# A change to a kernel

A Trainium2 kernel in raw Bass. Each change is traced through the code before it is run; then its result is given, and at the end why.

## The inputs

From the reference program:

~~~python
kernel_name = 'mk_adj_ffn_d1_adj_r2_e9e28b'
~~~

The reference program's inputs, by name, type and shape:

~~~text
x: float32 [4096, 128]
adj: int32 [4096, 4096]
L0_gnn_weight: float32 [256, 128]
L0_gnn_bias: float32 [128]
L0_ffn_Wr: float32 [128, 8]
L0_ffn_br: float32 [8]
L0_ffn_W1: float32 [8, 128, 256]
L0_ffn_b1: float32 [8, 256]
L0_ffn_W2: float32 [8, 256, 128]
L0_ffn_b2: float32 [8, 128]
L0_ffn_gamma: float32 [128]
L0_ffn_beta: float32 [128]
~~~

## The kernel

This version passes the check below. Parts that the changes do not touch are left out, as marked.

~~~python
import math
from contextlib import ExitStack
import concourse.bass as bass
from concourse import mybir
from concourse.alu_op_type import AluOpType as ALU
F32 = mybir.dt.float32
F32R = mybir.dt.float32r
F16 = mybir.dt.float16
I32 = mybir.dt.int32
U32 = mybir.dt.uint32
ACT = mybir.ActivationFunctionType
AX = mybir.AxisListType
def gnn_moe_kernel(nc, x, adj, gnn_weight, gnn_bias, Wr, br, W1, b1, W2, b2, gamma, beta, out):
    P = 128
    Q, L = 4, 32
    N, D = x.shape
    E, _, F = W1.shape
    T = N // P
    QS = N // Q
    NB = T // 2
    BR = QS // NB
    SPLIT = 4096.0
    EPS = 1e-5
    CAPACITY = float(math.ceil(N * 1.25 / E))
    TOPK = 2
    NC = F // P
    HC = TOPK * NC
    TC = 4
    NF = T // TC
    FW = TC * P
    PEEL = 5
    with ExitStack() as ctx:
        def sb(name, shape, dt=F32):
            return ctx.enter_context(nc.sbuf_tensor(name, shape, dt))
        def sem(name):
            return ctx.enter_context(nc.semaphore(name))
        adj_raw = [sb(f"adj_raw{s}", [P, Q, 2, QS], I32) for s in range(2)]
        adj_pair = sb("adj_pair", [P, Q, QS, 2], F16)
        adj_t = [sb(f"adj_t{s}", [P, Q, L, 2 * L], F16) for s in range(2)]
        deg_part = [sb(f"deg_part{s}", [P, Q, 2]) for s in range(2)]
        deg_spread = [sb(f"deg_spread{s}", [P, 2, Q, L // 2, 2]) for s in range(2)]
        xs_parts = sb("xs_parts", [P, T, 2, D], F16)
        x_res = sb("x_res", [P, T, D])
# ... lines 44 to 49 left out
        b1_all = sb("b1_all", [P, E * NC])
        wg = sb("wg", [P, 2, D])
# ... lines 52 to 60 left out
        neg_half = sb("neg_half", [P, 8])
# ... lines 62 to 68 left out
        mv2 = [sb(f"mv2_{s}", [P, 2, 2]) for s in range(2)]
        var2 = sb("var2", [P, 2])
        rstd2 = [sb(f"rstd2_{s}", [P, 2]) for s in range(2)]
        rdeg = sb("rdeg", [P, 2])
        agg_sb = sb("agg_sb", [P, 2 * P])
        xs_t = sb("xs_t", [P, 2 * P])
        col_sum = sb("col_sum", [P, NB])
        route = sb("route", [P, 24, E])
        top_idx = sb("top_idx", [P, 8], U32)
        b1_sel = sb("b1_sel", [P, TOPK, NC])
# ... lines 79 to 84 left out
        w1_all = free[:, 0:E * F]
        w2_all = free[:, E * F:E * F + E * NC * D].rearrange("p (k d) -> p k d", k=E * NC)
        b2_all = free[:, E * F + E * NC * D:E * F + E * NC * D + E * D]
        free1 = adj_raw[1][:, :, :, :].rearrange("p k e s -> p (k e s)").bitcast(F32)
        def slots(n):
            return [free1[:, (n + s) * FW:(n + s + 1) * FW].rearrange("p (t d) -> p t d", t=TC) for s in range(2)]
# ... lines 91 to 95 left out
        bank = [ctx.enter_context(nc.psum_tensor(f"bank{i}", [P, 512], F32)) for i in range(8)]
        p_agg = [bank[0], bank[1]]
        p_xst, p_xnt, p_nb, p_self, p_deg = bank[2], bank[3], bank[4], bank[5], bank[6]
        p_logit = bank[7]
        x_in = sem("x_in")
        weights_in = sem("weights_in")
        eps_set = sem("eps_set")
        late_in = sem("late_in")
        xn2_kept = sem("xn2_kept")
        adj_in = [[sem(f"adj_in{s}_{e}") for e in range(2)] for s in range(2)]
        consts_done = sem("consts_done")
# ... lines 107 to 112 left out
        low_done = sem("low_done")
        cast_done = sem("cast_done")
        turned = sem("turned")
        spread_done = sem("spread_done")
        agg_done = sem("agg_done")
        xst_done = sem("xst_done")
        agg_copied = sem("agg_copied")
        proj_done = sem("proj_done")
        self_added = sem("self_added")
        x2_done = sem("x2_done")
        bn2_done = sem("bn2_done")
        stats2_done = sem("stats2_done")
# ... lines 125 to 128 left out
        xnt_copied = sem("xnt_copied")
        xn_lo_done = sem("xn_lo_done")
        w1_ready = sem("w1_ready")
        beta_added = sem("beta_added")
        chain = sem("chain")
        wr_scaled = sem("wr_scaled")
        b1_turned = sem("b1_turned")
# ... lines 136 to 138 left out
        sel_done = sem("sel_done")
# ... lines 140 to 150 left out
        stored = [sem(f"stored{s}") for s in range(2)]
        x_q = x.rearrange("(q b a) f -> q a b f", q=Q, b=T, a=L)
        out_q = out.rearrange("(q b a) f -> q a b f", q=Q, b=T, a=L)
        adj_v = adj.rearrange("(k n c e) (q s) -> n e q c k s", k=Q, n=NB, c=L, e=2, q=Q)
        block = ctx.enter_context(nc.Block())
        def live(b):
            return not isinstance(b, int) or 0 <= b < NB
        def load_adj(eng, b, s, e, q):
            eng.dma_start(adj_raw[s][32 * q:32 * q + 32, :, e, :], adj_v[b, e, q]).then_inc(adj_in[s][e], 16)
        @block.sync
        def _(sp):
            for q in range(2):
                sp.dma_start(x_res[32 * q:32 * q + 32, :, :], x_q[q]).then_inc(x_in, 16)
            for s in range(2):
                for e in range(2):
                    for q in range(2):
                        load_adj(sp, s, s, e, q)
            with sp.Fori(2, NB - 1, 2) as b0:
                for s in range(2):
                    b = b0 + s
                    for e in range(2):
                        sp.wait_ge(cast_done, 8 * b - 12 + 4 * e)
                        for q in range(2):
                            load_adj(sp, b, s, e, q)
            for f in range(NF):
                sp.wait_ge(result_done, TC * (f + 1))
                for q in range(Q):
                    sp.dma_start(out_q[q][:, TC * f:TC * f + TC, :], result[f % 2][32 * q:32 * q + 32, :, :])\
                      .then_inc(stored[f % 2], 16)
            for s in range(2):
                sp.wait_ge(stored[s], 16 * Q * NF // 2)
        @block.scalar
        def _(act):
            for q in range(2, Q):
                act.dma_start(x_res[32 * q:32 * q + 32, :, :], x_q[q]).then_inc(x_in, 16)
            for s in range(2):
                for e in range(2):
                    for q in range(2, Q):
                        load_adj(act, s, s, e, q)
            for g in range(4):
                act.wait_ge(norm1_done, 8 * (g + 1))
                act.activation(xs_parts[:, 8 * g:8 * g + 8, 0, :], xs[:, 8 * g:8 * g + 8, :], ACT.Copy)\
                   .then_inc(high_done, 1)
            def refill(g, s, e, q):
                if e == 0 and live(g + 1) and (not isinstance(g, int) or g >= 1):
                    act.wait_ge(cast_done, 8 * g)
                    load_adj(act, g + 1, 1 - s, 1, q)
                if e == 1 and live(g + 2):
                    act.wait_ge(cast_done, 8 * g + 4)
                    load_adj(act, g + 2, s, 0, q)
            def step(g, s):
                if live(g):
                    if not isinstance(g, int) or g >= 2:
                        act.wait_ge(spread_done, 2 * g - 2)
                    for e in range(2):
                        act.wait_ge(adj_in[s][e], 32 * (g - s) + 64)
                        for k in range(Q):
                            if e == 0 and (not isinstance(g, int) or g >= 1):
                                act.wait_ge(turned, 4 * g - 3 + k)
                            act.activation(adj_pair[:, k, :, e], adj_raw[s][:, k, e, :], ACT.Copy,
                                           accum_out=deg_part[s][:, k, e:e + 1]).then_inc(cast_done, 1)
                            if k < 2:
                                refill(g, s, e, 2 + k)
                if live(g - 4):
                    b = g - 4
                    act.wait_ge(xnt_done, b + 1)
                    act.activation(xn_hi[:, bass.ds(b * 2 * P, 2 * P)], p_xnt[:, 0:2 * P], ACT.Copy,
                                   accum_out=col_sum[:, bass.ds(b, 1)]).then_inc(xnt_copied, 1)
                if live(g - 1):
                    b = g - 1
                    if not isinstance(b, int) or b >= 1:
                        act.wait_ge(proj_done, b)
                    act.wait_ge(agg_done, b + 1)
                    act.activation(agg_sb[:, :].rearrange("p (h k a) -> p k h a", h=2, k=Q),
                                   p_agg[1 - s][:, 0:2 * P].rearrange("p (k h a) -> p k h a", k=Q, h=2), ACT.Copy)\
                       .then_inc(agg_copied, 1)
                    act.wait_ge(xst_done, b + 1)
                    act.activation(xs_t[:, :], p_xst[:, 0:2 * P], ACT.Copy).then_inc(agg_copied, 1)
            for g in range(PEEL):
                step(g, g % 2)
            with act.Fori(PEEL, NB - 4, 2) as g0:
                for j in range(2):
                    step(g0 + j, (PEEL + j) % 2)
# ... lines 234 to 236 left out
            act.activation(route[:, 2, :], route[:, 0, :], ACT.Exp, bias=route[:, 1, 0:1],
                           accum_out=route[:, 3, 0:1]).then_inc(exp_done, 1)
            act.wait_ge(exp_asked, 2)
            act.activation(route[:, 10, :], route[:, 8, :], ACT.Exp, bias=route[:, 9, 0:1],
                           accum_out=route[:, 11, 0:1]).then_inc(exp_done, 1)
            act.wait_ge(exp_asked, 3)
            act.activation(route[:, 15, 0:TOPK], route[:, 13, 0:TOPK], ACT.Exp, bias=route[:, 14, 0:1],
                           accum_out=route[:, 16, 0:1]).then_inc(exp_done, 1)
            act.wait_ge(sel_done, 1)
            def gelus(f, s):
                for k in range(HC):
                    act.wait_ge(hid_mm_done, HC * f + k + 1)
                    if k == 0 and (not isinstance(f, int) or f >= 2):
                        act.wait_ge(y_mm_done, TC * f - TC)
                    act.activation(hid[s][k], bank[k][:, :], ACT.Gelu, bias=b1_sel[:, k // NC, k % NC:k % NC + 1])\
                       .then_inc(gelu_done, 1)
# ... lines 253 to 258 left out
        def _(pool):
# ... lines 260 to 268 left out
            pool.memset(ident[:, :], 0.0).then_inc(pool_step, 1)
            pool.memset(neg_half[:, :], -0.5).then_inc(pool_step, 1)
            pool.memset(eps_const[:, :], EPS).then_inc(eps_set, 1)
            pool.memset(split_const[:, :], SPLIT).then_inc(consts_done, 1)
            pool.wait_ge(pool_step, 2)
            pool.affine_select(out=ident[:, :], in_=ident[:, :], compare_op=ALU.not_equal, fill=1.0, base=0,
                               pattern=[[-1, P]], channel_multiplier=1).then_inc(consts_done, 1)
            pool.wait_ge(consts_done, 2)
            pool.tensor_copy(ident16[:, :], ident[:, :]).then_inc(consts_done, 1)
            pool.tensor_tensor(lane_mask[:, :], ident[:, 0:L], ident[:, L:2 * L], ALU.add).then_inc(pool_step, 1)
            for q in range(2, Q):
                pool.wait_ge(pool_step, q + 1)
# ... lines 281 to 283 left out
            for g in range(4):
                r = rstd1[:, 8 * g:8 * g + 8]
                pool.wait_ge(stats1_done, 8 * (g + 1))
                pool.tensor_scalar(r, mv1[:, 8 * g:8 * g + 8, 1], EPS, None, ALU.add).then_inc(pool_step, 1)
                pool.wait_ge(pool_step, 5 + 3 * g + 1)
                pool.tensor_tensor(r, r, neg_half[:, 0:8], ALU.pow).then_inc(pool_step, 1)
                pool.wait_ge(pool_step, 5 + 3 * g + 2)
                pool.tensor_scalar(r, r, SPLIT, None, ALU.mult).then_inc(pool_step, 1)
                pool.wait_ge(pool_step, 5 + 3 * g + 3)
                pool.engine_nop().then_inc(rstd1_done, 1)
            def step(g, s):
                if live(g - 3):
                    b = g - 3
                    pool.wait_ge(stats2_done, 2 * b + 2)
                    pool.tensor_tensor(var2[:, :], mv2[1 - s][:, :, 1], eps_const[:, 0:2], ALU.add).then_inc(var2_done, 1)
                    pool.wait_ge(var2_done, b + 1)
                    pool.tensor_tensor(rstd2[1 - s][:, :], var2[:, :], neg_half[:, 0:2], ALU.pow)\
                        .then_inc(rstd2_done, 1)
                if live(g):
                    pool.wait_ge(cast_done, 8 * g + 8)
                    if not isinstance(g, int) or g >= 2:
                        pool.wait_ge(proj_done, g - 1)
                    for h in range(2):
                        pool.tensor_tensor(
                            deg_spread[s][:, h, :, :, :],
                            lane_mask[:, 16 * h:16 * h + 16].unsqueeze(1).unsqueeze(3).broadcast_to([P, Q, 16, 2]),
                            deg_part[s][:, :, :].unsqueeze(2).broadcast_to([P, Q, 16, 2]), ALU.mult)\
                            .then_inc(spread_done, 1)
                if live(g - 3):
                    pool.wait_ge(norm2_done, 2 * b + 2)
                    pool.tensor_copy(xs[:, bass.ds(2 * b, 2), :], xn_stage[1 - s][:, :, :]).then_inc(xn2_kept, 1)
                    pool.tensor_tensor(x_res[:, bass.ds(2 * b, 2), :], x2_stage[1 - s][:, :, :], beta_all[:, :].unsqueeze(1).broadcast_to([P, 2, D]), ALU.add)\
                        .then_inc(beta_added, 1)
            pool.wait_ge(weights_in, 16 * 7)
            pool.wait_ge(eps_set, 1)
            pool.wait_ge(low_done, 4)
            for g in range(PEEL):
                step(g, g % 2)
            with pool.Fori(PEEL, NB - 2, 2) as g0:
                for j in range(2):
                    step(g0 + j, (PEEL + j) % 2)
            step(NB - 1, 1)
            pool.wait_ge(cast_done, 8 * (NB - 1))
            pool.dma_start(w1_all.rearrange("d (e f) -> d e f", e=E), W1.rearrange("e d f -> d e f"))\
                .then_inc(late_in, 16)
            pool.dma_start(w2_all, W2.rearrange("e (c f) d -> f (e c) d", c=NC)).then_inc(late_in, 16)
            pool.dma_start(b2_all, b2.rearrange("e d -> (e d)").partition_broadcast(P)).then_inc(late_in, 16)
            for g in range(NB, NB + 3):
                step(g, g % 2)
            def skips(f, s):
                pool.tensor_tensor(skip[s], xs[:, bass.ds(TC * f, TC), :],
                                   b2_sel[:, :].unsqueeze(1).broadcast_to([P, TC, D]), ALU.add)\
                    .then_inc(skip_done, 1)
            def rstds(f, s):
                pool.wait_ge(stats3_done, TC * (f + 1))
                pool.tensor_tensor(var3[s][:, :], mv3[s][:, :, 1], eps_const[:, :], ALU.add).then_inc(var3_done, 1)
                pool.wait_ge(var3_done, f + 1)
                pool.tensor_tensor(rstd3[s][:, :], var3[s][:, :], neg_half[:, 0:TC], ALU.pow)\
                    .then_inc(rstd3_done, 1)
            pool.wait_ge(sel_done, 1)
            pool.wait_ge(xn2_kept, NB)
            skips(0, 0)
            skips(1, 1)
# ... lines 347 to 354 left out
        def _(dve):
            dve.wait_ge(x_in, 16 * Q)
            for b0 in range(0, T, 4):
                for b in range(b0, b0 + 4):
                    dve.bn_stats(bn6[:, b, :], x_res[:, b, :]).then_inc(bn1_done, 1)
                for b in range(b0, b0 + 4):
                    dve.wait_ge(bn1_done, b + 1)
                    dve.bn_aggr(mv1[:, b, :], bn6[:, b, :]).then_inc(stats1_done, 1)
            for g in range(4):
                dve.wait_ge(rstd1_done, g + 1)
                for b in range(8 * g, 8 * g + 8):
                    dve.tensor_scalar(xs[:, b, :], x_res[:, b, :], mv1[:, b, 0:1], rstd1[:, b:b + 1],
                                      ALU.subtract, ALU.mult).then_inc(norm1_done, 1)
            for g in range(4):
                dve.wait_ge(high_done, g + 1)
                dve.wait_ge(norm1_done, 8 * (g + 1))
                dve.tensor_tensor(xs_parts[:, 8 * g:8 * g + 8, 1, :], xs[:, 8 * g:8 * g + 8, :],
                                  xs_parts[:, 8 * g:8 * g + 8, 0, :], ALU.subtract).then_inc(low_done, 1)
            def turn(g, s, k):
                dve.wait_ge(cast_done, 8 * g + 5 + k)
                dve.transpose(adj_t[s][:, k, :, :].rearrange("p b r -> p (b r)").bitcast(U32),
                              adj_pair[:, k, :, :].rearrange("p s e -> p (s e)").bitcast(U32)).then_inc(turned, 1)
            def residual_and_stats(b, s):
                dve.wait_ge(proj_done, b + 1)
                if not isinstance(b, int) or b >= 2:
                    dve.wait_ge(beta_added, b - 1)
                dve.scalar_tensor_tensor(x2_stage[s][:, :, :], p_self[:, 0:2 * P].rearrange("p (h d) -> p h d", h=2),
                                         1.0 / SPLIT, x_res[:, bass.ds(2 * b, 2), :], ALU.mult, ALU.add).then_inc(self_added, 1)
                dve.reciprocal(rdeg[:, :], p_deg[:, 0:2]).then_inc(self_added, 1)
                dve.wait_ge(self_added, 2 * b + 2)
                for h in range(2):
                    xh = x2_stage[s][:, h, :]
                    dve.scalar_tensor_tensor(xh, p_nb[:, h * P:h * P + P], rdeg[:, h:h + 1], xh,
                                             ALU.mult, ALU.add).then_inc(x2_done, 1)
                dve.wait_ge(x2_done, 2 * b + 2)
                for h in range(2):
                    dve.bn_stats(bn6b[:, h, :], x2_stage[s][:, h, :]).then_inc(bn2_done, 1)
            def aggregate_stats(s):
                for h in range(2):
                    dve.bn_aggr(mv2[s][:, h, :], bn6b[:, h, :]).then_inc(stats2_done, 1)
            def normalise(b, s):
                dve.wait_ge(rstd2_done, b + 1)
                dve.wait_ge(stats2_done, 2 * b + 2)
                if not isinstance(b, int) or b >= 2:
                    dve.wait_ge(xnt_done, b - 1)
                    dve.wait_ge(xn2_kept, b - 1)
                for h in range(2):
                    dve.tensor_scalar(xn_stage[s][:, h, :],
                                      x2_stage[s][:, h, :],
                                      mv2[s][:, h, 0:1], rstd2[s][:, h:h + 1],
                                      ALU.subtract, ALU.mult).then_inc(norm2_done, 1)
            def low_part(b):
                dve.wait_ge(xnt_copied, b + 1)
                cols = bass.ds(b * 2 * P, 2 * P)
                dve.tensor_tensor(xn_lo[:, cols], p_xnt[:, 0:2 * P], xn_hi[:, cols].bitcast(F32), ALU.subtract)\
                   .then_inc(xn_lo_done, 1)
            def step(g, s):
                if live(g - 3):
                    dve.wait_ge(bn2_done, 2 * g - 4)
                if live(g):
                    if not isinstance(g, int) or g >= 2:
                        dve.wait_ge(agg_done, g - 1)
                    turn(g, s, 0)
                if live(g - 3):
                    aggregate_stats(1 - s)
                if live(g):
                    turn(g, s, 1)
                    turn(g, s, 2)
                if live(g - 3):
                    normalise(g - 3, 1 - s)
                if live(g):
                    turn(g, s, 3)
                if live(g - 2):
                    residual_and_stats(g - 2, s)
                if live(g - 4):
                    low_part(g - 4)
            for g in range(PEEL):
                step(g, g % 2)
            with dve.Fori(PEEL, NB - 2, 2) as g0:
                for j in range(2):
                    step(g0 + j, (PEEL + j) % 2)
# ... lines 436 to 438 left out
            def link(ins):
                links[0] += 1
                ins.then_inc(chain, 1)
                dve.wait_ge(chain, links[0])
            def row(i, n=E):
                return route[:, i, 0:n]
            dve.wait_ge(weights_in, 16 * 7)
            dve.wait_ge(b1_turned, 1)
            link(dve.tensor_copy(b1_all[:, :], p_logit[:, P:P + E * NC]))
            dve.wait_ge(xnt_copied, NB)
            link(dve.reduce_sum(row(20, 1), col_sum[:, :], AX.X))
            dve.tensor_scalar(row(21), wr[:, :], row(20, 1), 1.0 / (N * SPLIT), ALU.mult, ALU.mult).then_inc(wr_scaled, 1)
            dve.wait_ge(logits_done, 1)
            link(dve.tensor_tensor(row(0), p_logit[:, 0:E], br_all[:, :], ALU.add))
            link(dve.reduce_max(row(17, 1), row(0), AX.X))
            dve.tensor_scalar(row(1, 1), row(17, 1), -1.0, None, ALU.mult).then_inc(exp_asked, 1)
            dve.wait_ge(exp_done, 1)
            link(dve.reciprocal(row(4, 1), row(3, 1)))
# ... lines 457 to 461 left out
            link(dve.reduce_max(row(17, 1), row(8), AX.X))
            dve.tensor_scalar(row(9, 1), row(17, 1), -1.0, None, ALU.mult).then_inc(exp_asked, 1)
            dve.wait_ge(exp_done, 2)
            link(dve.reciprocal(row(4, 1), row(11, 1)))
            link(dve.tensor_scalar(row(12), row(10), row(4, 1), None, ALU.mult))
            link(dve.max(row(13), row(12)))
            link(dve.max_index(top_idx[:, :], row(13), row(12)))
            dve.tensor_scalar(row(14, 1), row(13, 1), -1.0, None, ALU.mult).then_inc(exp_asked, 1)
            chosen = [dve.value_load(top_idx[0:1, k:k + 1], min_val=0, max_val=E - 1) for k in range(TOPK)]
            dve.wait_ge(late_in, 48)
            for k in range(TOPK):
                dve.tensor_copy(w1_hi[:, k * F:k * F + F], w1_all[:, bass.ds(chosen[k] * F, F)]).then_inc(w1_ready, 1)
            for k in range(TOPK):
                dve.wait_ge(w1_ready, k + 1)
                dve.tensor_tensor(w1_lo[:, k * F:k * F + F], w1_all[:, bass.ds(chosen[k] * F, F)],
                                  w1_hi[:, k * F:k * F + F].bitcast(F32), ALU.subtract).then_inc(w1_ready, 1)
            for k in range(TOPK):
                dve.tensor_copy(b1_sel[:, k, :], b1_all[:, bass.ds(chosen[k] * NC, NC)])
            dve.wait_ge(exp_done, 3)
            link(dve.reciprocal(row(4, 1), row(16, 1)))
            link(dve.tensor_scalar(row(19, TOPK), row(15, TOPK), row(4, 1), None, ALU.mult))
            for k in range(TOPK):
                dve.tensor_scalar(w2_sel[:, NC * k:NC * k + NC, :], w2_all[:, bass.ds(chosen[k] * NC, NC), :],
# ... lines 485 to 487 left out
            dve.scalar_tensor_tensor(b2_sel[:, :], b2_all[:, bass.ds(chosen[1] * D, D)], route[:, 19, 1:2],
                                     b2_sel[:, :], ALU.mult, ALU.add).then_inc(sel_done, 1)
            def add_up(f, s):
                dve.wait_ge(y_mm_done, TC * f + TC)
                dve.wait_ge(skip_done, f + 1)
                dve.tensor_tensor(ysum[s], bank[4 + s][:, :].rearrange("p (t d) -> p t d", t=TC), skip[s],
                                  ALU.add).then_inc(ysum_done, 1)
                dve.wait_ge(ysum_done, f + 1)
                for t in range(TC):
                    dve.bn_stats(bn6c[s][:, t, :], ysum[s][:, t, :]).then_inc(bn3_done, 1)
            def centre(f, s):
                for t in range(TC):
                    dve.bn_aggr(mv3[s][:, t, :], bn6c[s][:, t, :]).then_inc(stats3_done, 1)
                dve.wait_ge(stats3_done, TC * f + TC)
                for t in range(TC):
                    dve.scalar_tensor_tensor(centred[s][:, t, :], ysum[s][:, t, :], mv3[s][:, t, 0:1],
                                             gamma_all[:, :], ALU.subtract, ALU.mult).then_inc(centred_done, 1)
            def emit(f, s):
                dve.wait_ge(rstd3_done, f + 1)
                dve.wait_ge(centred_done, TC * f + TC)
                if not isinstance(f, int) or f >= 2:
                    dve.wait_ge(stored[s], 8 * Q * (f - s))
                for t in range(TC):
                    dve.scalar_tensor_tensor(result[s][:, t, :], centred[s][:, t, :], rstd3[s][:, t:t + 1],
                                             x_res[:, bass.ds(TC * f + t, 1), :].rearrange("p o d -> p (o d)"),
                                             ALU.mult, ALU.add).then_inc(result_done, 1)
            def pipelined(f, s):
                add_up(f, s)
                dve.wait_ge(bn3_done, TC * f + TC)
                emit(f - 1, 1 - s)
                centre(f, s)
            dve.wait_ge(beta_added, NB)
            add_up(0, 0)
            dve.wait_ge(bn3_done, TC)
# ... lines 522 to 530 left out
        def _(pe):
            pe.wait_ge(weights_in, 16 * 7)
            pe.wait_ge(consts_done, 3)
            pe.transpose(p_logit[:, P:P + E * NC], b1_rows[:, :], ident[0:E * NC, 0:E * NC]).then_inc(b1_turned, 1)
            def aggregate(g, s):
                pe.wait_ge(turned, 4 * g + 4)
                if not isinstance(g, int) or g >= 2:
                    pe.wait_ge(agg_copied, 2 * g - 2)
                for b in range(T):
                    if isinstance(g, int) and g == 0 and b % 8 == 0:
                        pe.wait_ge(low_done, b // 8 + 1)
                    for part in range(2):
                        mm = pe.matmul(p_agg[s][:, 0:2 * P].rearrange("p (k r) -> p k r", k=Q), xs_parts[:, b, part, :],
                                       adj_t[s][:, :, b, :], start=(b == 0 and part == 0),
                                       stop=(b == T - 1 and part == 1))
                mm.then_inc(agg_done, 1)
                if not isinstance(g, int) or g >= 1:
                    pe.wait_ge(agg_copied, 2 * g)
                for h in range(2):
                    for part in range(2):
                        mm = pe.matmul(p_xst[:, h * P:h * P + P],
                                       xs_parts[:, bass.ds(2 * g + h, 1), part, :].rearrange("p o d -> p (o d)"),
                                       ident16[:, :], start=(part == 0), stop=(part == 1))
                mm.then_inc(xst_done, 1)
            def project(b):
                pe.wait_ge(agg_copied, 2 * b + 2)
                if not isinstance(b, int) or b >= 1:
                    pe.wait_ge(x2_done, 2 * b)
                for h in range(2):
                    pe.matmul(p_nb[:, h * P:h * P + P], agg_sb[:, h * P:h * P + P], wg[:, 0, :], start=True, stop=True)
                for h in range(2):
                    pe.matmul(p_self[:, h * P:h * P + P], xs_t[:, h * P:h * P + P], wg[:, 1, :],
                              start=True, stop=False)
                    pe.matmul(p_self[:, h * P:h * P + P], split_const[0:1, :], bg_row[0:1, :],
                              start=False, stop=True)
                pe.wait_ge(spread_done, 2 * b + 2)
            def counts(b, s):
                for h in range(2):
                    mm = pe.matmul(p_deg[:, h:h + 1], deg_spread[s][:, h, :, :, :].rearrange("p k a e -> p (k a e)"),
                                   split_const[:, 0:1], start=True, stop=True)
                mm.then_inc(proj_done, 1)
            def turn_xn(b, s):
                pe.wait_ge(norm2_done, 2 * b + 2)
                if not isinstance(b, int) or b >= 1:
                    pe.wait_ge(xn_lo_done, b)
                for h in range(2):
                    mm = pe.transpose(p_xnt[:, h * P:h * P + P], xn_stage[s][:, h, :], ident[:, :])
                mm.then_inc(xnt_done, 1)
            def step(g, s):
                if live(g):
                    aggregate(g, s)
                if live(g - 1):
                    project(g - 1)
                    counts(g - 1, 1 - s)
                if live(g - 3):
                    turn_xn(g - 3, 1 - s)
            for g in range(PEEL):
                step(g, g % 2)
            with pe.Fori(PEEL, NB - 2, 2) as g0:
                for j in range(2):
                    step(g0 + j, (PEEL + j) % 2)
            for g in range(NB - 1, NB + 3):
                step(g, g % 2)
            pe.wait_ge(wr_scaled, 1)
            pe.matmul(p_logit[:, 0:E], split_const[:, :], route[:, 21, :], start=True, stop=True).then_inc(logits_done, 1)
            pe.wait_ge(w1_ready, 2 * TOPK)
            pe.wait_ge(xn_lo_done, NB)
            def hidden(f):
                for k in range(HC):
                    if not isinstance(f, int) or f >= 1:
                        pe.wait_ge(gelu_done, HC * f - HC + k + 1)
                    ks, cols = slice(k * P, k * P + P), bass.ds(f * FW, FW)
                    pe.matmul(bank[k][:, :], w1_hi[:, ks], xn_hi[:, cols], start=True, stop=False)
                    pe.matmul(bank[k][:, :], w1_hi[:, ks], xn_lo[:, cols], start=False, stop=False)
                    pe.matmul(bank[k][:, :], w1_lo[:, ks], xn_hi[:, cols], start=False, stop=True)\
                        .then_inc(hid_mm_done, 1)
            def combine(f, s):
                if not isinstance(f, int) or f >= 2:
                    pe.wait_ge(ysum_done, f - 1)
                pe.wait_ge(gelu_done, HC * f + HC)
                for t in range(TC):
                    for k in range(HC):
                        mm = pe.matmul(bank[4 + s][:, t * P:t * P + P], hid[s][k][:, t * P:t * P + P],
                                       w2_sel[:, k, :], start=(k == 0), stop=(k == HC - 1))
                    mm.then_inc(y_mm_done, 1)
            hidden(0)
            hidden(1)
            pe.wait_ge(sel_done, 1)
            combine(0, 0)
            hidden(2)
# ... lines 621 to 629 left out
_INS = ['x', 'adj', 'L0_gnn_weight', 'L0_gnn_bias', 'L0_ffn_Wr', 'L0_ffn_br', 'L0_ffn_W1', 'L0_ffn_b1',
        'L0_ffn_W2', 'L0_ffn_b2', 'L0_ffn_gamma', 'L0_ffn_beta']
_OUTS = [((4096, 128), 'float32')]
def kernel(**inputs):
# ... lines 634 to 639 left out
    for name in _INS:
        a = _np.ascontiguousarray(inputs[name])
        arrays[f"in_{name}_dram"] = a
        args.append(nc.dram_tensor(f"in_{name}_dram", a.shape, _mybir.dt.from_np(a.dtype), kind="ExternalInput").ap())
    for i, (shape, dtype) in enumerate(_OUTS):
        dt = _mybir.dt.from_np(_np.dtype(dtype))
        args.append(nc.dram_tensor(f"out_{i}_dram", shape, dt, kind="ExternalOutput").ap())
# ... lines 647 to 650 left out
~~~

## The check

Each version is built for the chip and then run in the instruction-level simulator with its race detector on. The run must end, and the outputs must be finite and agree with the reference within bounds. A version can fail by a data race, a semaphore race, a deadlock, NaN or inf, wrong values, a read of memory that it has not written, or a refusal by the build. The simulator fills memory that was never written with NaN and refuses most reads of bytes that still belong to an earlier tile.

## Change 1, to the kernel above

~~~diff
--- before.py
+++ after.py
@@ -28,6 +28,7 @@
     TC = 4
     NF = T // TC
     FW = TC * P
+    LAST = NB - 1
     PEEL = 5
     with ExitStack() as ctx:
         def sb(name, shape, dt=F32):
@@ -69,7 +70,7 @@
         mv2 = [sb(f"mv2_{s}", [P, 2, 2]) for s in range(2)]
         var2 = sb("var2", [P, 2])
         rstd2 = [sb(f"rstd2_{s}", [P, 2]) for s in range(2)]
-        rdeg = sb("rdeg", [P, 2])
+        rdeg = [sb(f"rdeg{s}", [P, 2]) for s in range(2)]
         agg_sb = sb("agg_sb", [P, 2 * P])
         xs_t = sb("xs_t", [P, 2 * P])
         col_sum = sb("col_sum", [P, NB])
@@ -100,6 +101,7 @@
         x_in = sem("x_in")
         weights_in = sem("weights_in")
         eps_set = sem("eps_set")
+        last_in = [sem(f"last_in{k}") for k in range(Q)]
         late_in = sem("late_in")
         xn2_kept = sem("xn2_kept")
         adj_in = [[sem(f"adj_in{s}_{e}") for e in range(2)] for s in range(2)]
@@ -117,7 +119,9 @@
         agg_done = sem("agg_done")
         xst_done = sem("xst_done")
         agg_copied = sem("agg_copied")
-        proj_done = sem("proj_done")
+        self_done = sem("self_done")
+        nb_done = sem("nb_done")
+        xst_copied = sem("xst_copied")
         self_added = sem("self_added")
         x2_done = sem("x2_done")
         bn2_done = sem("bn2_done")
@@ -129,6 +133,7 @@
         xnt_copied = sem("xnt_copied")
         xn_lo_done = sem("xn_lo_done")
         w1_ready = sem("w1_ready")
+        b1_ready = sem("b1_ready")
         beta_added = sem("beta_added")
         chain = sem("chain")
         wr_scaled = sem("wr_scaled")
@@ -151,12 +156,16 @@
         stored = [sem(f"stored{s}") for s in range(2)]
         x_q = x.rearrange("(q b a) f -> q a b f", q=Q, b=T, a=L)
         out_q = out.rearrange("(q b a) f -> q a b f", q=Q, b=T, a=L)
+        adj_last = adj.rearrange("(k n c e) (q s) -> n k q c e s", k=Q, n=NB, c=L, e=2, q=Q)[LAST]
         adj_v = adj.rearrange("(k n c e) (q s) -> n e q c k s", k=Q, n=NB, c=L, e=2, q=Q)
         block = ctx.enter_context(nc.Block())
         def live(b):
             return not isinstance(b, int) or 0 <= b < NB
         def load_adj(eng, b, s, e, q):
             eng.dma_start(adj_raw[s][32 * q:32 * q + 32, :, e, :], adj_v[b, e, q]).then_inc(adj_in[s][e], 16)
+        def load_last(eng, k, q):
+            eng.dma_start(adj_raw[LAST % 2][32 * q:32 * q + 32, k, :, :], adj_last[k, q])\
+                .then_inc(last_in[k], 16)
         @block.sync
         def _(sp):
             for q in range(2):
@@ -165,13 +174,24 @@
                 for e in range(2):
                     for q in range(2):
                         load_adj(sp, s, s, e, q)
-            with sp.Fori(2, NB - 1, 2) as b0:
-                for s in range(2):
-                    b = b0 + s
-                    for e in range(2):
-                        sp.wait_ge(cast_done, 8 * b - 12 + 4 * e)
-                        for q in range(2):
-                            load_adj(sp, b, s, e, q)
+            def refill(b, s):
+                for e in range(2):
+                    sp.wait_ge(cast_done, 8 * b - 12 + 4 * e)
+                    for q in range(2):
+                        load_adj(sp, b, s, e, q)
+            with sp.Fori(2, LAST - 2, 2) as b0:
+                refill(b0, 0)
+                refill(b0 + 1, 1)
+            refill(LAST - 1, 0)
+            for k in range(Q):
+                sp.wait_ge(cast_done, 8 * (LAST - 2) + 5 + k)
+                for q in range(2):
+                    load_last(sp, k, q)
+            sp.wait_ge(cast_done, 8 * LAST)
+            sp.dma_start(w1_all.rearrange("d (e f) -> d e f", e=E), W1.rearrange("e d f -> d e f"))\
+              .then_inc(late_in, 16)
+            sp.dma_start(w2_all, W2.rearrange("e (c f) d -> f (e c) d", c=NC)).then_inc(late_in, 16)
+            sp.dma_start(b2_all, b2.rearrange("e d -> (e d)").partition_broadcast(P)).then_inc(late_in, 16)
             for f in range(NF):
                 sp.wait_ge(result_done, TC * (f + 1))
                 for q in range(Q):
@@ -192,40 +212,68 @@
                 act.activation(xs_parts[:, 8 * g:8 * g + 8, 0, :], xs[:, 8 * g:8 * g + 8, :], ACT.Copy)\
                    .then_inc(high_done, 1)
             def refill(g, s, e, q):
-                if e == 0 and live(g + 1) and (not isinstance(g, int) or g >= 1):
+                if e == 0 and live(g + 1) and (not isinstance(g, int) or 1 <= g < LAST - 1):
                     act.wait_ge(cast_done, 8 * g)
                     load_adj(act, g + 1, 1 - s, 1, q)
-                if e == 1 and live(g + 2):
+                if e == 1 and live(g + 2) and (not isinstance(g, int) or g < LAST - 2):
                     act.wait_ge(cast_done, 8 * g + 4)
                     load_adj(act, g + 2, s, 0, q)
+            def cast(s, k, e):
+                act.activation(adj_pair[:, k, :, e], adj_raw[s][:, k, e, :], ACT.Copy,
+                               accum_out=deg_part[s][:, k, e:e + 1]).then_inc(cast_done, 1)
+            def copies(g, s):
+                if live(g - 1):
+                    b = g - 1
+                    act.wait_ge(xst_done, b + 1)
+                    if not isinstance(b, int) or b >= 1:
+                        act.wait_ge(self_done, b)
+                    act.activation(xs_t[:, :], p_xst[:, 0:2 * P], ACT.Copy).then_inc(xst_copied, 1)
+                if live(g - 2):
+                    b = g - 2
+                    act.wait_ge(agg_done, b + 1)
+                    if not isinstance(b, int) or b >= 1:
+                        act.wait_ge(nb_done, b)
+                    act.activation(agg_sb[:, :].rearrange("p (h k a) -> p k h a", h=2, k=Q),
+                                   p_agg[s][:, 0:2 * P]
+                                   .rearrange("p (k h a) -> p k h a", k=Q, h=2), ACT.Copy).then_inc(agg_copied, 1)
             def step(g, s):
                 if live(g):
                     if not isinstance(g, int) or g >= 2:
                         act.wait_ge(spread_done, 2 * g - 2)
+                if isinstance(g, int) and g == LAST:
+                    for k in range(Q):
+                        act.wait_ge(last_in[k], 16 * Q)
+                        act.wait_ge(turned, 4 * g - 3 + k)
+                        cast(s, k, 0)
+                        cast(s, k, 1)
+                        if k == 0:
+                            copies(g, s)
+                elif live(g):
                     for e in range(2):
                         act.wait_ge(adj_in[s][e], 32 * (g - s) + 64)
                         for k in range(Q):
                             if e == 0 and (not isinstance(g, int) or g >= 1):
                                 act.wait_ge(turned, 4 * g - 3 + k)
-                            act.activation(adj_pair[:, k, :, e], adj_raw[s][:, k, e, :], ACT.Copy,
-                                           accum_out=deg_part[s][:, k, e:e + 1]).then_inc(cast_done, 1)
+                            cast(s, k, e)
                             if k < 2:
                                 refill(g, s, e, 2 + k)
+                            if isinstance(g, int) and g == LAST - 2 and e == 1 and k >= 1:
+                                act.wait_ge(cast_done, 8 * g + 4 + k)
+                                load_last(act, k - 1, 2)
+                                load_last(act, k - 1, 3)
+                            if isinstance(g, int) and g == LAST - 1 and e == 0 and k == 0:
+                                act.wait_ge(cast_done, 8 * g)
+                                load_last(act, Q - 1, 2)
+                                load_last(act, Q - 1, 3)
+                        if e == 0:
+                            copies(g, s)
+                else:
+                    copies(g, s)
                 if live(g - 4):
                     b = g - 4
                     act.wait_ge(xnt_done, b + 1)
                     act.activation(xn_hi[:, bass.ds(b * 2 * P, 2 * P)], p_xnt[:, 0:2 * P], ACT.Copy,
                                    accum_out=col_sum[:, bass.ds(b, 1)]).then_inc(xnt_copied, 1)
-                if live(g - 1):
-                    b = g - 1
-                    if not isinstance(b, int) or b >= 1:
-                        act.wait_ge(proj_done, b)
-                    act.wait_ge(agg_done, b + 1)
-                    act.activation(agg_sb[:, :].rearrange("p (h k a) -> p k h a", h=2, k=Q),
-                                   p_agg[1 - s][:, 0:2 * P].rearrange("p (k h a) -> p k h a", k=Q, h=2), ACT.Copy)\
-                       .then_inc(agg_copied, 1)
-                    act.wait_ge(xst_done, b + 1)
-                    act.activation(xs_t[:, :], p_xst[:, 0:2 * P], ACT.Copy).then_inc(agg_copied, 1)
             for g in range(PEEL):
                 step(g, g % 2)
             with act.Fori(PEEL, NB - 4, 2) as g0:
@@ -242,7 +290,8 @@
             act.wait_ge(exp_asked, 3)
             act.activation(route[:, 15, 0:TOPK], route[:, 13, 0:TOPK], ACT.Exp, bias=route[:, 14, 0:1],
                            accum_out=route[:, 16, 0:1]).then_inc(exp_done, 1)
-            act.wait_ge(sel_done, 1)
+            act.activation(route[:, 22, 0:1], neg_half[:, 0:1], ACT.Gelu)
+            act.wait_ge(b1_ready, 2)
             def gelus(f, s):
                 for k in range(HC):
                     act.wait_ge(hid_mm_done, HC * f + k + 1)
@@ -302,7 +351,7 @@
                 if live(g):
                     pool.wait_ge(cast_done, 8 * g + 8)
                     if not isinstance(g, int) or g >= 2:
-                        pool.wait_ge(proj_done, g - 1)
+                        pool.wait_ge(self_done, g - 1)
                     for h in range(2):
                         pool.tensor_tensor(
                             deg_spread[s][:, h, :, :, :],
@@ -323,11 +372,6 @@
                 for j in range(2):
                     step(g0 + j, (PEEL + j) % 2)
             step(NB - 1, 1)
-            pool.wait_ge(cast_done, 8 * (NB - 1))
-            pool.dma_start(w1_all.rearrange("d (e f) -> d e f", e=E), W1.rearrange("e d f -> d e f"))\
-                .then_inc(late_in, 16)
-            pool.dma_start(w2_all, W2.rearrange("e (c f) d -> f (e c) d", c=NC)).then_inc(late_in, 16)
-            pool.dma_start(b2_all, b2.rearrange("e d -> (e d)").partition_broadcast(P)).then_inc(late_in, 16)
             for g in range(NB, NB + 3):
                 step(g, g % 2)
             def skips(f, s):
@@ -371,20 +415,23 @@
                 dve.tensor_tensor(xs_parts[:, 8 * g:8 * g + 8, 1, :], xs[:, 8 * g:8 * g + 8, :],
                                   xs_parts[:, 8 * g:8 * g + 8, 0, :], ALU.subtract).then_inc(low_done, 1)
             def turn(g, s, k):
-                dve.wait_ge(cast_done, 8 * g + 5 + k)
+                dve.wait_ge(cast_done, 8 * g + (2 * k + 2 if isinstance(g, int) and g == LAST else 5 + k))
                 dve.transpose(adj_t[s][:, k, :, :].rearrange("p b r -> p (b r)").bitcast(U32),
                               adj_pair[:, k, :, :].rearrange("p s e -> p (s e)").bitcast(U32)).then_inc(turned, 1)
-            def residual_and_stats(b, s):
-                dve.wait_ge(proj_done, b + 1)
+            def self_term(b, s):
+                dve.wait_ge(self_done, b + 1)
                 if not isinstance(b, int) or b >= 2:
                     dve.wait_ge(beta_added, b - 1)
                 dve.scalar_tensor_tensor(x2_stage[s][:, :, :], p_self[:, 0:2 * P].rearrange("p (h d) -> p h d", h=2),
-                                         1.0 / SPLIT, x_res[:, bass.ds(2 * b, 2), :], ALU.mult, ALU.add).then_inc(self_added, 1)
-                dve.reciprocal(rdeg[:, :], p_deg[:, 0:2]).then_inc(self_added, 1)
+                                         1.0 / SPLIT, x_res[:, bass.ds(2 * b, 2), :], ALU.mult, ALU.add)\
+                   .then_inc(self_added, 1)
+                dve.reciprocal(rdeg[s][:, :], p_deg[:, 0:2]).then_inc(self_added, 1)
+            def residual_and_stats(b, s):
+                dve.wait_ge(nb_done, b + 1)
                 dve.wait_ge(self_added, 2 * b + 2)
                 for h in range(2):
                     xh = x2_stage[s][:, h, :]
-                    dve.scalar_tensor_tensor(xh, p_nb[:, h * P:h * P + P], rdeg[:, h:h + 1], xh,
+                    dve.scalar_tensor_tensor(xh, p_nb[:, h * P:h * P + P], rdeg[s][:, h:h + 1], xh,
                                              ALU.mult, ALU.add).then_inc(x2_done, 1)
                 dve.wait_ge(x2_done, 2 * b + 2)
                 for h in range(2):
@@ -428,6 +475,8 @@
                     residual_and_stats(g - 2, s)
                 if live(g - 4):
                     low_part(g - 4)
+                if live(g - 1):
+                    self_term(g - 1, 1 - s)
             for g in range(PEEL):
                 step(g, g % 2)
             with dve.Fori(PEEL, NB - 2, 2) as g0:
@@ -471,12 +520,12 @@
             dve.wait_ge(late_in, 48)
             for k in range(TOPK):
                 dve.tensor_copy(w1_hi[:, k * F:k * F + F], w1_all[:, bass.ds(chosen[k] * F, F)]).then_inc(w1_ready, 1)
-            for k in range(TOPK):
-                dve.wait_ge(w1_ready, k + 1)
+                dve.wait_ge(w1_ready, 2 * k + 1)
                 dve.tensor_tensor(w1_lo[:, k * F:k * F + F], w1_all[:, bass.ds(chosen[k] * F, F)],
                                   w1_hi[:, k * F:k * F + F].bitcast(F32), ALU.subtract).then_inc(w1_ready, 1)
             for k in range(TOPK):
-                dve.tensor_copy(b1_sel[:, k, :], b1_all[:, bass.ds(chosen[k] * NC, NC)])
+                dve.tensor_copy(b1_sel[:, k, :], b1_all[:, bass.ds(chosen[k] * NC, NC)])\
+                   .then_inc(b1_ready, 1)
             dve.wait_ge(exp_done, 3)
             link(dve.reciprocal(row(4, 1), row(16, 1)))
             link(dve.tensor_scalar(row(19, TOPK), row(15, TOPK), row(4, 1), None, ALU.mult))
@@ -532,43 +581,48 @@
             pe.wait_ge(weights_in, 16 * 7)
             pe.wait_ge(consts_done, 3)
             pe.transpose(p_logit[:, P:P + E * NC], b1_rows[:, :], ident[0:E * NC, 0:E * NC]).then_inc(b1_turned, 1)
-            def aggregate(g, s):
-                pe.wait_ge(turned, 4 * g + 4)
-                if not isinstance(g, int) or g >= 2:
-                    pe.wait_ge(agg_copied, 2 * g - 2)
-                for b in range(T):
+            def aggregate(g, s, tiles, k0=0, k1=Q):
+                for b in tiles:
                     if isinstance(g, int) and g == 0 and b % 8 == 0:
                         pe.wait_ge(low_done, b // 8 + 1)
                     for part in range(2):
-                        mm = pe.matmul(p_agg[s][:, 0:2 * P].rearrange("p (k r) -> p k r", k=Q), xs_parts[:, b, part, :],
-                                       adj_t[s][:, :, b, :], start=(b == 0 and part == 0),
-                                       stop=(b == T - 1 and part == 1))
-                mm.then_inc(agg_done, 1)
+                        mm = pe.matmul(p_agg[s][:, 2 * L * k0:2 * L * k1].rearrange("p (k r) -> p k r", k=k1 - k0),
+                                       xs_parts[:, b, part, :], adj_t[s][:, k0:k1, b, :],
+                                       start=(b == 0 and part == 0), stop=(b == T - 1 and part == 1))
+                return mm
+            def turn_xs(g):
                 if not isinstance(g, int) or g >= 1:
-                    pe.wait_ge(agg_copied, 2 * g)
+                    pe.wait_ge(xst_copied, g)
+                else:
+                    pe.wait_ge(low_done, 1)
                 for h in range(2):
                     for part in range(2):
                         mm = pe.matmul(p_xst[:, h * P:h * P + P],
                                        xs_parts[:, bass.ds(2 * g + h, 1), part, :].rearrange("p o d -> p (o d)"),
                                        ident16[:, :], start=(part == 0), stop=(part == 1))
                 mm.then_inc(xst_done, 1)
-            def project(b):
-                pe.wait_ge(agg_copied, 2 * b + 2)
-                if not isinstance(b, int) or b >= 1:
-                    pe.wait_ge(x2_done, 2 * b)
-                for h in range(2):
-                    pe.matmul(p_nb[:, h * P:h * P + P], agg_sb[:, h * P:h * P + P], wg[:, 0, :], start=True, stop=True)
+            def own_part(g, s):
+                pe.wait_ge(xst_copied, g + 1)
+                if not isinstance(g, int) or g >= 1:
+                    pe.wait_ge(self_added, 2 * g)
                 for h in range(2):
                     pe.matmul(p_self[:, h * P:h * P + P], xs_t[:, h * P:h * P + P], wg[:, 1, :],
                               start=True, stop=False)
                     pe.matmul(p_self[:, h * P:h * P + P], split_const[0:1, :], bg_row[0:1, :],
                               start=False, stop=True)
-                pe.wait_ge(spread_done, 2 * b + 2)
-            def counts(b, s):
+                pe.wait_ge(spread_done, 2 * g + 2)
                 for h in range(2):
                     mm = pe.matmul(p_deg[:, h:h + 1], deg_spread[s][:, h, :, :, :].rearrange("p k a e -> p (k a e)"),
                                    split_const[:, 0:1], start=True, stop=True)
-                mm.then_inc(proj_done, 1)
+                mm.then_inc(self_done, 1)
+            def neighbour_part(b):
+                pe.wait_ge(agg_copied, b + 1)
+                if not isinstance(b, int) or b >= 1:
+                    pe.wait_ge(x2_done, 2 * b)
+                for h in range(2):
+                    mm = pe.matmul(p_nb[:, h * P:h * P + P], agg_sb[:, h * P:h * P + P], wg[:, 0, :],
+                                   start=True, stop=True)
+                mm.then_inc(nb_done, 1)
             def turn_xn(b, s):
                 pe.wait_ge(norm2_done, 2 * b + 2)
                 if not isinstance(b, int) or b >= 1:
@@ -577,19 +631,35 @@
                     mm = pe.transpose(p_xnt[:, h * P:h * P + P], xn_stage[s][:, h, :], ident[:, :])
                 mm.then_inc(xnt_done, 1)
             def step(g, s):
+                last = isinstance(g, int) and g == LAST
                 if live(g):
-                    aggregate(g, s)
+                    turn_xs(g)
+                    pe.wait_ge(turned, 4 * g + (2 if last else 4))
+                    if not isinstance(g, int) or g >= 2:
+                        pe.wait_ge(agg_copied, g - 1)
+                    if last:
+                        aggregate(g, s, range(T), 0, 2)
+                    else:
+                        aggregate(g, s, range(T // 2))
                 if live(g - 1):
-                    project(g - 1)
-                    counts(g - 1, 1 - s)
+                    neighbour_part(g - 1)
                 if live(g - 3):
                     turn_xn(g - 3, 1 - s)
+                if live(g):
+                    if last:
+                        pe.wait_ge(turned, 4 * g + 4)
+                        aggregate(g, s, range(T), 2, 4).then_inc(agg_done, 1)
+                    else:
+                        own_part(g, s)
+                        aggregate(g, s, range(T // 2, T)).then_inc(agg_done, 1)
+                    if last:
+                        own_part(g, s)
             for g in range(PEEL):
                 step(g, g % 2)
             with pe.Fori(PEEL, NB - 2, 2) as g0:
                 for j in range(2):
                     step(g0 + j, (PEEL + j) % 2)
-            for g in range(NB - 1, NB + 3):
+            for g in range(LAST, NB + 3):
                 step(g, g % 2)
             pe.wait_ge(wr_scaled, 1)
             pe.matmul(p_logit[:, 0:E], split_const[:, :], route[:, 21, :], start=True, stop=True).then_inc(logits_done, 1)
~~~

### Trace

1. Hunks in order.
   - `LAST` = 15.
   - `rdeg` becomes two slots.
   - Semaphores: `last_in[0..3]`, `self_done`, `nb_done`, `xst_copied` and `b1_ready` arrive; `proj_done` goes.
   - `adj_last` and `load_last` load block 15 by k into `adj_raw[1]`.
   - SP: shorter loop, last loads, weight loads into `w1_all`, `w2_all`, `b2_all`.
   - ACT: narrower `refill`, per-k last casts, `copies` moved earlier, with `agg_sb` one step later.
   - ACT: a Gelu into `route` row 22, then `b1_ready` in place of `sel_done`.
   - Pool: `self_done`, weight DMAs removed.
   - DVE: `turn` counts, `self_term` split off, w1 loop merged.
   - PE: `turn_xs`, halved `aggregate`, `own_part`, `neighbour_part`, new `step`.

2. Sizes. N=4096 gives T=32, NB=16, QS=1024. `rdeg` grows by 8 bytes per partition. Seven net semaphores are added. The printed uses of `proj_done` are all replaced; left-out lines cannot be checked for it.

3. Do the block-15 loads overwrite raw data not yet cast? For g=13, `cast_done` starts at 104; e=0 ends at 108, and e=1, k=0..3 reach 109..112. SP waits `8 * (LAST - 2) + 5 + k` = 109+k before loading k. ACT at k=1,2,3 waits 109,110,111 and loads k-1 = 0,1,2. It loads k=3 in g=14 after 112. Each wait covers both e of that k. `last_in[k]` gets two DMAs from SP and two from ACT, 64 in all, and the cast waits for `16 * Q` = 64, so the full sum is needed.

4. Is any block loaded twice or never? SP's loop takes b0=2,4,...,12, so blocks 2..13, then `refill(LAST - 1, 0)` takes 14. ACT's dynamic steps run 5..12: g=12 loads 13 (e=1) and 14 (e=0). Static g=13 loads 14 (e=1); its e=1 refill is cut by `g < LAST - 2`, and g=14's e=0 refill by `g < LAST - 1`. Block 13's wait is 32*12+64 = 448, seven blocks of 64. The view `adj_last[k, q]` is [c,e,s] = [32,2,1024], matching `adj_raw[1][32q.., k, :, :]`. Counts agree.

5. Are the weight loads safe on SP? SP waits 8*15 = 120, the count the removed Pool code used, when every block-14 cast is finished. The three DMAs still add 48 to `late_in`. The Trainium skill's DMA page confines casts and accumulates to GpSimd. These are plain fp32 copies if `free` is fp32; its definition is left out, though `free1` and the arithmetic on `w1_all` point that way. Nothing printed makes them illegal.

6. Last casts: k waits `turned` 57+k, which is block 14's transpose k, before overwriting `adj_pair[:, k]`. Two casts bring `cast_done` to 120+2k+2, exactly DVE's new wait. Pool still waits 128. `deg_part[1]` is guarded by `spread_done` 28, block 13's spreads.

7. Can the xs path race? `turn_xs(g)` waits `xst_copied` g before rewriting `p_xst`. ACT waits `xst_done` b+1 to read it and `self_done` b before rewriting `xs_t`. `own_part(g)` waits `xst_copied` g+1. At g=0, `turn_xs` reads tiles 0 and 1, covered by `low_done` 1; `aggregate(0)` waits 1..4, each before its own eight tiles are read. Both directions are closed.

8. Is `p_agg` parity right? In `copies(g, s)`, b=g-2 has parity s, so `p_agg[s]` is the right bank. PE's g writes that bank after `agg_copied` g-1, the copy of g-2. `agg_sb` is rewritten after `nb_done` b and read after `agg_copied` b+1. At g=17, b=15 reads bank 1 after `agg_done` 16.

9. Do the split accumulations lose partial sums? Ordinary blocks start at b=0 and finish with b=16..31; matmuls between the halves go to banks 2 to 6 other than this bank. For block 15, columns 0:128 finish all 32 tiles before columns 128:256 begin with `start`. The PSUM page says first_mm clears bits over the bank but not data, so the finished half survives.

10. `own_part` writes `p_self` and `p_deg` after `self_added` 2g. `self_term` increments once after each bank's read, so 2g covers block g-1's two reads. `neighbour_part(b)` waits `x2_done` 2b before rewriting `p_nb`. Pool rewrites `deg_spread[s]` after `self_done` g-1, when block g-2's counts are done.

11. `self_term(g-1)` writes `x2_stage[1-s]` in the very step where `normalise(g-3)` reads that slot. Is Pool's read behind it? `beta_added` b-1 = g-2 means the add for block g-3 is finished, and Pool reached it after `norm2_done`. So both readers are past. `rdeg` of parity b was last read by residual b-2, whose `x2_done` wait precedes. `residual_and_stats(b)` waits `self_added` 2b+2, which is exactly both results of `self_term(b)`.

12. Does the new order deadlock? Middle trip g=8:
    - ACT e=0 needs `turned` 32 from DVE step 7.
    - `copies(8)` needs `xst_done` 8 (start of PE step 7), `self_done` 7, `agg_done` 7 and `nb_done` 6, all from PE step 6 at latest.
    - That releases `neighbour_part(6)` and `own_part(7)` in PE step 7.
    - PE's `turn_xn(4)` needs `norm2_done` 10 and `xn_lo_done` 4 from DVE step 7.
    - ACT's `xnt_done` 5 comes after `copies(8)`, which already released it.
    - DVE step 8 ends on `self_done` 8 and `beta_added` 6; Pool step 8 needs cast 72, `self_done` 7 and that step's norm.
    
    No edge returns.

13. First and last trips. PE step 0's `own_part(0)` needs ACT `copies(1)`, after casts needing only DVE step 0. At 15, ACT calls `copies(15)` after k=0, releasing `own_part(14)` and `turn_xs(15)`. PE step 15's `neighbour_part(14)` needs `copies(16)`, whose `agg_done` 15 is PE step 14. `own_part(15)` needs `xst_copied` 16, `self_added` 30 and `spread_done` 32, all reachable. `neighbour_part(15)` in PE step 16 needs `copies(17)`, then DVE step 17 finishes. The left-out ACT and DVE tail loops must reach those steps; ACT's previous lag (`live(g - 4)`) already required 19.

14. Tail. ACT's Gelu reads `neg_half`; Pool waited `pool_step` 2 before everything that later raised `spread_done`, on which ACT waited. Row 22 has no other printed user. `b1_ready` 2 means both `b1_sel` copies finished. Third Exp precedes this wait, so DVE's `exp_done` 3 is not blocked. The w1 loop's counts are 1,2,3,4 with waits 1 and 3; PE waits 4.

15. Does dropping `sel_done` let Gelu write `hid` too soon? Each waits `hid_mm_done`, which follows `xn_lo_done` 16 and all pipeline matmuls. The alias of `hid` is left out.

16. Nothing printed stays open. The riskiest access is `self_term` rewriting `x2_stage`, closed by `dve.wait_ge(beta_added, b - 1)`; next is the early block-15 load, closed by the 109+k waits. The residual doubt lies in left-out aliases. Forecast: a pass.

Verdict before the run: it passes the check (chance of passing: 88 in 100).

### Result

The version passed the check.

## Why change 1 passed

A near version read memory that it had not written, or went out of bounds:

~~~text
RuntimeError: Attempt to read data for sbuf tensor xs_parts (id: 15) accessed memory that's uninitialized
~~~

From that version to this one:

~~~diff
--- before.py
+++ after.py
@@ -291,5 +291,5 @@
             act.activation(route[:, 15, 0:TOPK], route[:, 13, 0:TOPK], ACT.Exp, bias=route[:, 14, 0:1],
                            accum_out=route[:, 16, 0:1]).then_inc(exp_done, 1)
-            act.activation(route[:, 22, 0:1], route[:, 15, 0:1], ACT.Gelu)
+            act.activation(route[:, 22, 0:1], neg_half[:, 0:1], ACT.Gelu)
             act.wait_ge(b1_ready, 2)
             def gelus(f, s):
@@ -594,4 +594,6 @@
                 if not isinstance(g, int) or g >= 1:
                     pe.wait_ge(xst_copied, g)
+                else:
+                    pe.wait_ge(low_done, 1)
                 for h in range(2):
                     for part in range(2):
~~~

The change moves the `xs_parts` transposing matmuls ahead of the aggregation. In the kernel before the change, `aggregate(0)` ran all 32 tiles first and waited `low_done` 1 to 4, so those waits also covered the later read into `p_xst`. Now `turn_xs(0)` opens PE's step 0. PE's earlier waits, `weights_in` and `consts_done`, say nothing about `xs_parts`, and the `turned` wait comes only after `turn_xs`.

The line that keeps it right is `pe.wait_ge(low_done, 1)` in the `else` branch. Block 0 reads tiles 0 and 1, both parts. DVE's first subtraction writes part 1 of tiles 0 to 7, and waits `high_done` 1, so ACT's part 0 of those tiles is finished too. For g>=1 no such line is needed: PE has already passed all four `low_done` waits inside `aggregate(0)`.

The near version lacks that branch. Its message names `xs_parts` as uninitialized. The message does not name the instruction. The only other line that differs, the input of ACT's Gelu, reads `route` or `neg_half` and never `xs_parts`, so the fault that the added wait removes is the unguarded read in `turn_xs(0)`. The rule comes from the code and the message: a moved read of another engine's data needs a wait of its own that covers the write, unless a wait that its engine has already passed covers it.

On a chip. No chip run of this version is shown, and a pass in the simulator leaves that open.

The trace in hindsight. The forecast was right. Step 7 decided it: it asked what covers `xs_parts` at g=0 and named `low_done` 1 for tiles 0 and 1, the wait the near version lacks.

Step 9 is false where it says matmuls between the halves "go to banks 2 to 6". `turn_xs` writes bank 2 before the first half; between the halves come banks 3 to 6. The conclusion stands.

Step 16 ranked `x2_stage` as riskiest, not the moved `xs_parts` read.

Steps 2, 5, 13 and 15 leaned on left-out lines. The pass settles, for the simulator, their doubts about other `proj_done` uses, the weight loads, the tail loops and the `hid` alias.

To carry over. When a read is moved ahead of a block whose waits also covered it, check the first trip for a wait of its own on the writer, and check that the count covers every part of the data read.
